# Start-up reschedule: convolution tiles 1, 2 and 3, attention chain, weight loads and mix clearing placed at new points across the engines

A Trainium2 kernel in raw Bass, reviewed for correctness before it was run.

## The reference

~~~python
import numpy as np
import jax
import jax.numpy as jnp
def _softmax(x, axis=-1):
    return jax.nn.softmax(x, axis=axis)
def _gelu(x):
    return jax.nn.gelu(x, approximate=True)
def _silu(x):
    return jax.nn.silu(x)
def _sigmoid(x):
    return jax.nn.sigmoid(x)
def _layernorm(x, axis=-1, eps=1e-05):
    m = jnp.mean(x, axis=axis, keepdims=True)
    v = jnp.var(x, axis=axis, keepdims=True)
    return (x - m) / jnp.sqrt(v + eps)
def _scatter_add(tgt, idx, src, axis=0):
    return tgt.at[idx].add(src)
def _segment_sum(src, seg, n):
    return jax.ops.segment_sum(src, seg, n)
kernel_name = 'mk_adaln_ffn_d2_seqx_r8_1f5007'
def setup_inputs(seed: int=0):
    np.random.seed(seed)
    _w = jnp.asarray
    def _rec_inputs():
        import jax
        import jax.numpy as jnp
        _rk = jax.random.key(seed)
        x = -0.000125 + 0.9999 * jax.random.normal(jax.random.fold_in(_rk, 1), (64, 32, 512), jnp.float32)
        _lenS = 32 - jax.random.randint(jax.random.fold_in(_rk, 7), (64,), 0, max(1, 32 // 4) + 1, jnp.int32)
        _lenS2 = 32 - jax.random.randint(jax.random.fold_in(_rk, 8), (64,), 0, max(1, 32 // 4) + 1, jnp.int32)
        cond_128 = 0.0061147 + 1.02565 * jax.random.normal(jax.random.fold_in(_rk, 11), (64, 128), jnp.float32)
        fside_S_0 = -0.022604 + 0.987366 * jax.random.normal(jax.random.fold_in(_rk, 12), (32,), jnp.float32)
        return (x, cond_128, fside_S_0)
    x, cond_128, fside_S_0 = _rec_inputs()
    def _L0_cond_setup():
        import jax, jax.numpy as jnp
        import numpy as np
        from jax import lax
        N, C_IN, L = (32, 32, 512)
        C_OUT, K, GROUPS = (32, 9, 4)
        C_DIM, PAD, STRIDE = (128, 4, 1)
        key = jax.random.key(seed)
        k1, k2, k3, k4, k5 = jax.random.split(key, 5)
        x = jax.random.normal(k1, (N, C_IN, L), dtype=jnp.float32)
        c = jax.random.normal(k2, (N, C_DIM), dtype=jnp.float32)
        weight = jax.random.normal(k3, (C_OUT, C_IN // GROUPS, K), dtype=jnp.float32)
        c_weight = jax.random.normal(k4, (C_OUT, C_DIM), dtype=jnp.float32)
        bias = jax.random.normal(k5, (C_OUT,), dtype=jnp.float32)
        return {'x': x, 'c': c, 'weight': weight, 'c_weight': c_weight, 'bias': bias}
    _L0_cond_all = _L0_cond_setup()
    _L0_cond_in = {k: v for k, v in _L0_cond_all.items() if k in ('weight', 'c_weight')}
    del _L0_cond_all
    def _L0_ffn_setup():
        import jax, jax.numpy as jnp
        import numpy as np
        QMAX = 127.0
        key = jax.random.key(seed)
        k1, k2 = jax.random.split(key)
        input_act = jax.random.normal(k1, (4, 256, 512), dtype=jnp.float32)
        weight = jax.random.normal(k2, (512, 512), dtype=jnp.float32) * 0.02
        return {'input_act': input_act, 'weight': weight}
    _L0_ffn_all = _L0_ffn_setup()
    _L0_ffn_in = {k: v for k, v in _L0_ffn_all.items() if k in ('weight',)}
    del _L0_ffn_all
    def _L1_cond_setup():
        import jax, jax.numpy as jnp
        import numpy as np
        K = 8
        T = 1.0
        D_EMBD = 128
        IN_C = 32
        OUT_C = 32
        BS = 32
        H = 512
        HID = 128
        key = jax.random.key(seed)
        ks = jax.random.split(key, 10)
        s = lambda fan_in: 1.0 / np.sqrt(fan_in)
        return {'x': jax.random.normal(ks[0], (BS, IN_C, H), dtype=jnp.float32), 'embedding': jax.random.normal(ks[1], (BS, D_EMBD), dtype=jnp.float32), 'W0': jax.random.normal(ks[2], (D_EMBD, HID), dtype=jnp.float32) * s(D_EMBD), 'b0': jnp.zeros((HID,), dtype=jnp.float32), 'W1': jax.random.normal(ks[3], (HID, HID), dtype=jnp.float32) * s(HID), 'b1': jnp.zeros((HID,), dtype=jnp.float32), 'W2': jax.random.normal(ks[4], (HID, K), dtype=jnp.float32) * s(HID), 'b2': jnp.zeros((K,), dtype=jnp.float32), 'weight': jax.random.normal(ks[5], (K, OUT_C, IN_C, 1), dtype=jnp.float32) * s(IN_C), 'bias_k': jax.random.normal(ks[6], (K, OUT_C), dtype=jnp.float32) * 0.1}
    _L1_cond_all = _L1_cond_setup()
    _L1_cond_in = {k: v for k, v in _L1_cond_all.items() if k in ('W0', 'b0', 'W1', 'b1', 'W2', 'b2', 'weight', 'bias_k')}
    del _L1_cond_all
    def _L1_ffn_setup():
        import jax, jax.numpy as jnp
        import numpy as np
        import math
        IN_DIM = 512
        FEATURES = 512
        BATCH, SEQ = (8, 256)
        key = jax.random.key(seed)
        kx, kk = jax.random.split(key)
        x = jax.random.normal(kx, (BATCH, SEQ, IN_DIM), dtype=jnp.float32)
        kernel = jax.random.randint(kk, (IN_DIM, FEATURES), 0, 2) > 0
        scale = jnp.asarray(1.0 / math.sqrt(IN_DIM), dtype=jnp.float32)
        return {'x': x, 'kernel': kernel, 'scale': scale}
    _L1_ffn_all = _L1_ffn_setup()
    _L1_ffn_in = {k: v for k, v in _L1_ffn_all.items() if k in ('kernel', 'scale')}
    del _L1_ffn_all
    return {'x': x, 'cond_128': cond_128, 'fside_S_0': fside_S_0, 'L0_cond_weight': _L0_cond_in['weight'], 'L0_cond_c_weight': _L0_cond_in['c_weight'], 'L0_ffn_weight': _L0_ffn_in['weight'], 'L1_cond_W0': _L1_cond_in['W0'], 'L1_cond_b0': _L1_cond_in['b0'], 'L1_cond_W1': _L1_cond_in['W1'], 'L1_cond_b1': _L1_cond_in['b1'], 'L1_cond_W2': _L1_cond_in['W2'], 'L1_cond_b2': _L1_cond_in['b2'], 'L1_cond_weight': _L1_cond_in['weight'], 'L1_cond_bias_k': _L1_cond_in['bias_k'], 'L1_ffn_kernel': _L1_ffn_in['kernel'], 'L1_ffn_scale': _L1_ffn_in['scale']}
def reference(x, cond_128, fside_S_0, L0_cond_weight, L0_cond_c_weight, L0_ffn_weight, L1_cond_W0, L1_cond_b0, L1_cond_W1, L1_cond_b1, L1_cond_W2, L1_cond_b2, L1_cond_weight, L1_cond_bias_k, L1_ffn_kernel, L1_ffn_scale):
    import jax
    import jax.numpy as jnp
    def _L0_cond_ref(x, c, weight, c_weight, bias):
        import jax, jax.numpy as jnp
        import numpy as np
        from jax import lax
        N, C_IN, L = (32, 32, 512)
        C_OUT, K, GROUPS = (32, 9, 4)
        C_DIM, PAD, STRIDE = (128, 4, 1)
        out = lax.conv_general_dilated(x, weight, window_strides=(STRIDE,), padding=[(PAD, PAD)], dimension_numbers=('NCH', 'OIH', 'NCH'), feature_group_count=GROUPS)
        ctx = jnp.einsum('nd,od->no', c, c_weight)
        out = out + ctx[:, :, None] + bias[None, :, None]
        return out
    def _L0_ffn_ref(input_act, weight):
        import jax, jax.numpy as jnp
        import numpy as np
        QMAX = 127.0
        w_scale = jnp.max(jnp.abs(weight), axis=-1, keepdims=True) / QMAX
        w_q = jnp.round(weight / w_scale).astype(jnp.int8)
        a_scale = jnp.max(jnp.abs(input_act), axis=-1, keepdims=True) / QMAX
        x_q = jnp.round(input_act / a_scale).astype(jnp.int8)
        acc = jnp.matmul(x_q.astype(jnp.int32), w_q.T.astype(jnp.int32))
        scale = a_scale * w_scale.T[None, :, :]
        out = (acc.astype(jnp.float32) * scale).astype(jnp.float16)
        return out
    def _L1_cond_ref(x, embedding, W0, b0, W1, b1, W2, b2, weight, bias_k):
        import jax, jax.numpy as jnp
        import numpy as np
        K = 8
        T = 1.0
        D_EMBD = 128
        IN_C = 32
        OUT_C = 32
        BS = 32
        H = 512
        HID = 128
        h = jax.nn.gelu(embedding @ W0 + b0, approximate=False)
        h = jax.nn.gelu(h @ W1 + b1, approximate=False)
        att = jax.nn.softmax((h @ W2 + b2) / T, axis=-1)
        agg_w = jnp.einsum('bk,koi->boi', att, weight[..., 0])
        agg_b = att @ bias_k
        out = jnp.einsum('boi,bih->boh', agg_w, x) + agg_b[:, :, None]
        return out
    def _L1_ffn_ref(x, kernel, scale):
        import jax, jax.numpy as jnp
        import numpy as np
        import math
        IN_DIM = 512
        FEATURES = 512
        BATCH, SEQ = (8, 256)
        w = kernel.astype(x.dtype) * 2.0 - 1.0
        return scale * jnp.einsum('bsi,if->bsf', x, w)
    x = x + _L0_ffn_ref(_L0_cond_ref(x, cond_128, L0_cond_weight, L0_cond_c_weight, fside_S_0), L0_ffn_weight)
    x = x + _L1_ffn_ref(_L1_cond_ref(x, cond_128, L1_cond_W0, L1_cond_b0, L1_cond_W1, L1_cond_b1, L1_cond_W2, L1_cond_b2, L1_cond_weight, L1_cond_bias_k), L1_ffn_kernel, L1_ffn_scale)
    return x
_drawn_inputs = setup_inputs
def setup_inputs(seed=0):
    import zlib
    import numpy as np
    out = dict(_drawn_inputs(seed))
    spreads = {'L1_cond_b0': (0.0, 0.606), 'L1_cond_b1': (0.0, 0.417), 'L1_cond_b2': (0.0, 0.332)}
    factors = {'L1_cond_bias_k': 8.0}
    for name, (base, spread) in spreads.items():
        noise = np.random.default_rng([zlib.crc32(name.encode()), seed]).standard_normal(out[name].shape)
        drawn = base * np.exp(spread * noise) if base else spread * noise
        out[name] = jnp.asarray(drawn.astype(out[name].dtype))
    for name, factor in factors.items():
        out[name] = (out[name] * factor).astype(out[name].dtype)
    return out
~~~

## The kernel before

This version passed the check below.

~~~python
from contextlib import ExitStack
import concourse.bass as bass
from concourse import mybir
P = 128
F32 = mybir.dt.float32
F32R = mybir.dt.float32r
F16 = mybir.dt.float16
U8 = mybir.dt.uint8
ALU = mybir.AluOpType
ACT = mybir.ActivationFunctionType
AX_X = mybir.AxisListType.X
QMAX = 127.0
HALF_BIAS = 1536.0
ROUND = 1.5 * 2.0 ** 23 + 0x6600
TINY = 1.2e-38
def adaln_ffn(nc, x, cond, fside, conv_w, cond_w, ffn0_w, w0, b0, w1, b1, w2, b2, mix_w, mix_b,
              ffn1_w, ffn1_scale, out):
    B, C, L = x.shape
    D = cond.shape[1]
    _, CG, TAPS = conv_w.shape
    G = C // CG
    NK = w2.shape[1]
    NB = P // C
    NT = B // NB
    LC = L // P
    JS = 3
    MS = TAPS // JS
    PAD = TAPS // 2
    XW = L + JS * (MS - 1)
    KC = JS * C
    OL = P // C
    OH = C // OL
    NQ = B * C // 512
    WARM = (8, 9)
    assert D == P and MS * JS == TAPS and KC + C == P and NT == 16 and OH * B <= 512 and NQ == 4
    x_rows = x.rearrange("b c l -> (b c) l")
    out_rows = out.rearrange("b c l -> (b c) l")
    with ExitStack() as ctx:
        def sb(name, shape, dt=F32):
            return ctx.enter_context(nc.sbuf_tensor(name, shape, dt))
        def sem(name):
            return ctx.enter_context(nc.semaphore(name))
        ident = sb("ident", [P, P])
        ident_h = sb("ident_h", [P, P], F16)
        ones = sb("ones", [P, P])
        ones_r = sb("ones_r", [2, P], F32R)
        half_col = sb("half_col", [P, 1])
        group_mask = sb("group_mask", [C, G])
        conv_raw = sb("conv_raw", [C, CG, TAPS])
        conv_spread = sb("conv_spread", [C, MS, JS, G, CG])
        conv_st = sb("conv_st", [P, MS - 1, C])
        conv_last = sb("conv_last", [P, 2, NB, C])
        bias_cb = sb("bias_cb", [P, B])
        fside_col = sb("fside_col", [P, 1])
        cond_raw = sb("cond_raw", [B, D])
        cond_w_raw = sb("cond_w_raw", [C, D])
        cond_T = sb("cond_T", [D, B + C])
        q_raw = sb("q_raw", [P, LC, L])
        q_round = sb("q_round", [P, LC, L])
        q_max = sb("q_max", [P, 3, LC])
        q_inv = sb("q_inv", [P, LC])
        wq = sb("wq", [P, LC, L], F16)
        w_scale = sb("w_scale", [P, L])
        w_diag = sb("w_diag", [P, LC, P])
        sign_raw = sb("sign_raw", [P, LC, L], U8)
        sign = sb("sign", [P, LC, L], F32R)
        scale_col = sb("scale_col", [P, 1])
        w0_sb = sb("w0_sb", [D, P])
        w1_sb = sb("w1_sb", [P, P])
        w2_sb = sb("w2_sb", [P, NK])
        b0_col = sb("b0_col", [P, 1])
        b1_col = sb("b1_col", [P, 1])
        b2_rows = sb("b2_rows", [B, NK])
        mixk = sb("mixk", [NK, C, C])
        mixb = sb("mixb", [NK, C])
        hid = sb("hid", [P, 2, B])
        att = sb("att", [B, 3, NK])
        att_s = sb("att_s", [B, 4])
        att_T = sb("att_T", [NK, B])
        aggb = sb("aggb", [B, 2, C], F32R)
        aggb_row = sb("aggb_row", [2, B * C], F32R)
        aggb_bc = sb("aggb_bc", [P, NT, P])
        mix = sb("mix", [P, NT, P])
        x3 = sb("x3", [P, 2, NB, XW])
        xr = sb("xr", [P, 2, L])
        row_max = sb("row_max", [P, 2])
        a_scale = sb("a_scale", [P, 2])
        a_floor = sb("a_floor", [P, 2])
        a_inv = sb("a_inv", [P, 2])
        rounded = sb("rounded", [P, 2, L])
        xq = sb("xq", [P, 2, LC, P], F16)
        delta = sb("delta", [P, 2, L], F16)
        x1 = sb("x1", [P, 3, L])
        z = sb("z", [P, 2, L])
        z_hi = sb("z_hi", [P, 2, L], F32R)
        z_lo = sb("z_lo", [P, 2, L], F32R)
        res = sb("res", [P, 2, L])
        ps = ctx.enter_context(nc.psum_tensor("ps", [P, 8, 512], F32))
        Y = [ps[:, 0, :], ps[:, 1, :]]
        TURN = [ps[:, 2, :], ps[:, 3, :]]
        ACC, FIN = ps[:, 4, :], ps[:, 6, :]
        Z = [ps[:, 5, :], ps[:, 7, :]]
        SMALL = Z[1]
        QTURN = [Z[0], FIN]
        BC = [FIN, Z[1]]
        warm_set = sem("warm_set"); pads_set = sem("pads_set"); quad_ones = [sem("quad_ones0"), sem("quad_ones1")]
        consts_set = sem("consts_set"); ident_part = sem("ident_part"); ident_ready = sem("ident_ready")
        ident_h_ready = sem("ident_h_ready"); mask_part = sem("mask_part"); mask_ready = sem("mask_ready")
        rows_zeroed = sem("rows_zeroed"); mix_zeroed = sem("mix_zeroed"); sign_ready = sem("sign_ready")
        cond_in = sem("cond_in"); conv_in = sem("conv_in"); fside_in = sem("fside_in")
        q_in = [sem("q_in0"), sem("q_in1")]; sign_in = sem("sign_in"); scale_in = sem("scale_in")
        w0_in = sem("w0_in"); mlp_in = sem("mlp_in"); mixk_in = sem("mixk_in")
        cond_turned = sem("cond_turned"); cond_copied = sem("cond_copied")
        spread_ready = sem("spread_ready"); conv_turned = sem("conv_turned"); conv_copied = sem("conv_copied")
        ctx_ready = sem("ctx_ready"); bias_copied = sem("bias_copied")
        h_mm = sem("h_mm"); h_ready = sem("h_ready")
        logits_mm = sem("logits_mm"); soft_step = sem("soft_step"); exp_ready = sem("exp_ready")
        att_ready = sem("att_ready"); att_turned = sem("att_turned"); att_copied = sem("att_copied")
        aggb_mm = sem("aggb_mm"); aggb_hi = sem("aggb_hi"); aggb_lo = sem("aggb_lo"); aggb_rows = sem("aggb_rows")
        agg_mm = sem("agg_mm"); agg_copied = sem("agg_copied"); bc_mm = sem("bc_mm"); bc_copied = sem("bc_copied")
        q_maxima = sem("q_maxima"); q_scales = sem("q_scales"); q_floored = sem("q_floored")
        q_inverted = sem("q_inverted"); q_rounded = sem("q_rounded"); q_turned = sem("q_turned")
        wq_ready = sem("wq_ready"); diag_ready = sem("diag_ready"); wsc_mm = sem("wsc_mm"); wsc_ready = sem("wsc_ready")
        x3_in = [sem("x3_in0"), sem("x3_in1")]
        xr_in = [sem("xr_in0"), sem("xr_in1")]
        stored = [sem("stored0"), sem("stored1")]
        bias_rows = sem("bias_rows"); conv_done = sem("conv_done"); max_done = sem("max_done")
        scale_part = sem("scale_part"); quant_done = sem("quant_done"); turn_done = sem("turn_done")
        xq_ready = sem("xq_ready"); ffn0_done = sem("ffn0_done"); delta_ready = sem("delta_ready")
        x1_ready = sem("x1_ready"); mix_done = sem("mix_done"); z_ready = sem("z_ready")
        hi_ready = sem("hi_ready"); lo_ready = sem("lo_ready"); ffn1_done = sem("ffn1_done")
        res_ready = sem("res_ready")
        def need(eng, s, value):
            if not isinstance(value, int) or value > 0:
                eng.wait_ge(s, value)
        def tile(k, off):
            return 2 * k + off, k + off // 2, off % 2
        def is_step(k, par, *numbers):
            return isinstance(k, int) and 2 * k + par in numbers
        def live(k, off):
            return not isinstance(k, int) or 0 <= 2 * k + off < NT
        def x1_slot(k, off):
            return x1[:, 2 if is_step(k, off, NT - 1) else off % 2, :]
        def steps(eng, lead, step, lags, last=NT):
            for i in range(2 * lead):
                step(i // 2, i % 2)
            with eng.Fori(lead, last // 2) as k:
                step(k, 0)
                step(k, 1)
            for i in range(last, NT + lags):
                step(i // 2, i % 2)
        def mix_block(b, ol):
            return mix[C * b:C * (b + 1), :, C * b + ol:C * (b + 1):OL]
        def agg_block(b, ol):
            return FIN[C * ol:C * (ol + 1), :].rearrange("p (o t b) -> p b t o", o=OH, b=NB)[:, b]
        block = ctx.enter_context(nc.Block())
        @block.sync
        def _(sp):
            sp.wait_ge(pads_set, 2)
            def step(k, par):
                if live(k, par):
                    t, half, s = tile(k, par)
                    need(sp, conv_done, t - 1)
                    for j in range(JS):
                        sp.dma_start(x3[C * j:C * j + C, s, :, PAD - j:PAD - j + L],
                                     x[bass.ds(NB * t, NB)].rearrange("b c l -> c b l")).then_inc(x3_in[s], 16)
                if live(k, par - 1):
                    t, half, s = tile(k, par - 1)
                    need(sp, x1_ready, t - 1)
                    sp.dma_start(xr[:, s, :], x_rows[bass.ds(P * t, P), :]).then_inc(xr_in[s], 16)
                if live(k, par - 5):
                    t, half, s = tile(k, par - 5)
                    sp.wait_ge(res_ready, t + 1)
                    sp.dma_start(out_rows[bass.ds(P * t, P), :], res[:, s, :]).then_inc(stored[s], 16)
            steps(sp, 3, step, 5)
            for s in range(2):
                sp.wait_ge(stored[s], 16 * (NT // 2))
        @block.tensor
        def _(pe):
            pe.wait_ge(warm_set, 1)
            for n in range(WARM[0]):
                pe.matmul(ACC[:, 0:P], ones[:], ones[:], start=True, stop=True)
            pe.wait_ge(ident_ready, 1)
            pe.wait_ge(cond_in, 32)
            pe.transpose(TURN[1][:, 0:B], cond_raw[:], ident[0:B, 0:B])
            pe.transpose(TURN[1][:, B:B + C], cond_w_raw[:], ident[0:C, 0:C]).then_inc(cond_turned, 1)
            pe.wait_ge(spread_ready, MS)
            for m in range(MS):
                mm = pe.transpose(TURN[0][0:KC, m * C:(m + 1) * C],
                                  conv_spread[:, m].rearrange("o j g c -> o (j g c)"), ident[0:C, 0:C])
            mm.then_inc(conv_turned, 1)
            for n in range(WARM[1]):
                pe.matmul(ACC[:, 0:P], ones[:], ones[:], start=True, stop=True)
            pe.wait_ge(cond_copied, 1)
            pe.matmul(SMALL[KC:P, 0:B], cond_T[:, B:B + C], cond_T[:, 0:B], start=True, stop=True).then_inc(ctx_ready, 1)
            pe.wait_ge(conv_copied, 2)
            pe.wait_ge(rows_zeroed, 1)
            pe.wait_ge(quad_ones[0], 1)
            def hidden1():
                pe.wait_ge(w0_in, 32)
                pe.matmul(ACC[:, 0:B], w0_sb[:], cond_T[:, 0:B], start=True, stop=True).then_inc(h_mm, 1)
            def hidden2():
                pe.wait_ge(h_ready, 1)
                pe.wait_ge(mlp_in, 64)
                pe.wait_ge(bias_copied, 1)
                pe.matmul(SMALL[:, 0:B], w1_sb[:], hid[:, 0, :], start=True, stop=True).then_inc(h_mm, 1)
            def ffn0_weights(a):
                pe.wait_ge(q_rounded, a + 1)
                need(pe, wq_ready, a - 1)
                for c in range(LC):
                    mm = pe.transpose(QTURN[a % 2].bitcast(F16)[:, P * c:P * (c + 1)],
                                      q_round[:, a, :].bitcast(F16)[:, 2 * P * c:2 * P * (c + 1):2], ident_h[:])
                mm.then_inc(q_turned, 1)
            def ffn0_scales():
                pe.wait_ge(diag_ready, LC)
                for a in range(LC):
                    mm = pe.matmul(ACC[:, P * a:P * (a + 1)], ones[:], w_diag[:, a, :], start=True, stop=True)
                mm.then_inc(wsc_mm, 1)
            def logits():
                pe.wait_ge(h_ready, 2)
                pe.matmul(SMALL[0:B, B:B + NK], hid[:, 1, :], w2_sb[:], start=True, stop=True).then_inc(logits_mm, 1)
            def attention():
                pe.wait_ge(att_ready, 1)
                pe.transpose(SMALL[0:NK, 0:B], att[:, 2, :], ident[0:B, 0:B]).then_inc(att_turned, 1)
                pe.wait_ge(att_copied, 1)
                pe.wait_ge(mixk_in, 32)
                pe.matmul(SMALL[0:B, 2 * B:2 * B + C], att_T[:], mixb[:], start=True, stop=True).then_inc(aggb_mm, 1)
            def mixing_weights():
                for h in range(OH):
                    mm = pe.matmul(FIN[:, B * h:B * (h + 1)],
                                   mixk[:, OL * h:OL * (h + 1), :].rearrange("k o c -> k (o c)"), att_T[:],
                                   start=True, stop=True)
                mm.then_inc(agg_mm, 1)
            def spread_bias(n):
                need(pe, bc_copied, n)
                for q in (n, n + 1):
                    pe.matmul(BC[q % 2], ones_r[:], aggb_row[:, 512 * q:512 * (q + 1)], start=True, stop=True)\
                      .then_inc(bc_mm, 1)
            def conv_tile(k, off):
                t, half, s = tile(k, off)
                pe.wait_ge(x3_in[s], 16 * JS * (half + 1))
                pe.wait_ge(bias_rows, t + 1)
                need(pe, quant_done, t - 1)
                for m in range(MS):
                    for b in range(NB):
                        w = conv_st[:, m, :] if m < MS - 1 else conv_last[:, s, b, :]
                        mm = pe.matmul(Y[s][C * b:C * (b + 1), :], w, x3[:, s, b, JS * m:JS * m + L],
                                       start=(m == 0), stop=(m == MS - 1), tile_position=(0, C * b))
                mm.then_inc(conv_done, 1)
            def turn_tile(k, off):
                t, half, s = tile(k, off)
                pe.wait_ge(quant_done, t + 1)
                for c in range(LC):
                    mm = pe.transpose(TURN[s].bitcast(F16)[:, P * c:P * (c + 1)],
                                      rounded[:, s, :].bitcast(F16)[:, 2 * P * c:2 * P * (c + 1):2], ident_h[:])
                mm.then_inc(turn_done, 1)
            def ffn0_tile(k, off):
                t, half, s = tile(k, off)
                pe.wait_ge(xq_ready, t + 1)
                need(pe, delta_ready, t)
                for c in range(LC):
                    mm = pe.matmul(ACC, xq[:, s, c, :], wq[:, c, :], start=(c == 0), stop=(c == LC - 1))
                mm.then_inc(ffn0_done, 1)
            def mix_tile(k, off):
                t, half, s = tile(k, off)
                pe.wait_ge(x1_ready, t + 1)
                need(pe, z_ready, t - 1)
                for c in range(LC):
                    mm = pe.matmul(Z[s][:, P * c:P * (c + 1)], x1_slot(k, off)[:, P * c:P * (c + 1)], mix[:, t, :],
                                   start=True, stop=True)
                mm.then_inc(mix_done, 1)
            def ffn1_tile(k, off):
                t, half, s = tile(k, off)
                pe.wait_ge(hi_ready, t + 1)
                need(pe, res_ready, t)
                for c in range(LC):
                    pe.matmul(FIN, z_hi[:, s, P * c:P * (c + 1)], sign[:, c, :], start=(c == 0), stop=False)
                pe.wait_ge(lo_ready, t + 1)
                for c in range(LC):
                    mm = pe.matmul(FIN, z_lo[:, s, P * c:P * (c + 1)], sign[:, c, :], start=False, stop=(c == LC - 1))
                mm.then_inc(ffn1_done, 1)
            def step(k, par):
                if is_step(k, par, 1):
                    pe.wait_ge(quad_ones[1], 1)
                if live(k, par):
                    conv_tile(k, par)
                if is_step(k, par, 0):
                    pe.wait_ge(ident_h_ready, 1)
                    hidden1()
                if is_step(k, par, 1):
                    hidden2()
                    ffn0_weights(0)
                    ffn0_weights(1)
                    ffn0_scales()
                    ffn0_weights(2)
                    ffn0_weights(3)
                    pe.wait_ge(wq_ready, LC)
                    pe.wait_ge(wsc_ready, 1)
                if is_step(k, par, 2):
                    attention()
                    mixing_weights()
                if is_step(k, par, 3):
                    spread_bias(2)
                if live(k, par - 1) and not is_step(k, par, NT):
                    ffn0_tile(k, par - 1)
                if is_step(k, par, 1):
                    logits()
                if is_step(k, par, 3):
                    pe.wait_ge(sign_ready, 1)
                    pe.wait_ge(bc_copied, NQ)
                if is_step(k, par, NT + 1):
                    mix_tile(k, par - 2)
                if live(k, par - 3):
                    ffn1_tile(k, par - 3)
                if live(k, par - 2) and not is_step(k, par, 2, NT, NT + 1):
                    mix_tile(k, par - 2)
                if live(k, par):
                    turn_tile(k, par)
                if is_step(k, par, 2):
                    pe.wait_ge(agg_copied, 2)
                    mix_tile(k, par - 2)
                    pe.wait_ge(aggb_rows, 32)
                    pe.wait_ge(consts_set, 2)
                    spread_bias(0)
                if is_step(k, par, NT - 1):
                    mix_tile(k, par - 1)
                    ffn0_tile(k, par)
            steps(pe, 2, step, 3, NT - 2)
        @block.vector
        def _(dve):
            for s in range(2):
                dve.memset(x3[0:KC, s, :, 0:PAD], 0.0)
                dve.memset(x3[0:KC, s, :, PAD - JS + 1 + L:XW], 0.0).then_inc(pads_set, 1)
            dve.memset(ones[:], 1.0).then_inc(warm_set, 1)
            dve.memset(ones_r[:].bitcast(F32), 1.0).then_inc(consts_set, 1)
            dve.memset(half_col[:], -HALF_BIAS).then_inc(consts_set, 1)
            dve.memset(x3[KC:P, 0], 1.0).then_inc(quad_ones[0], 1)
            dve.wait_ge(conv_in, 16)
            dve.wait_ge(mask_ready, 1)
            for m in range(MS):
                dve.tensor_tensor(conv_spread[:, m],
                                  conv_raw[:, :, JS * m:JS * (m + 1)].rearrange("o c j -> o j c").unsqueeze(2)
                                  .to_broadcast([C, JS, G, CG]),
                                  group_mask[:].unsqueeze(1).unsqueeze(3).to_broadcast([C, JS, G, CG]),
                                  ALU.mult).then_inc(spread_ready, 1)
            dve.wait_ge(cond_turned, 1)
            dve.tensor_copy(cond_T[:], TURN[1][:, 0:B + C]).then_inc(cond_copied, 1)
            dve.wait_ge(conv_turned, 1)
            dve.tensor_copy(conv_st[0:KC], TURN[0][0:KC, 0:(MS - 1) * C].rearrange("p (m o) -> p m o", m=MS - 1))\
               .then_inc(conv_copied, 1)
            dve.tensor_copy(conv_last[0:KC].rearrange("p s b o -> p (s b) o"),
                            TURN[0][0:KC, (MS - 1) * C:MS * C].unsqueeze(1).to_broadcast([KC, 2 * NB, C]))\
               .then_inc(conv_copied, 1)
            dve.wait_ge(ctx_ready, 1)
            dve.wait_ge(fside_in, 16)
            dve.tensor_scalar(bias_cb[KC:P, :], SMALL[KC:P, 0:B], fside_col[KC:P, 0:1], None, ALU.add)\
               .then_inc(bias_copied, 1)
            for a in range(LC):
                dve.wait_ge(q_in[a // 2], 16)
                dve.tensor_reduce(q_max[:, 0, a:a + 1], q_raw[:, a, :], AX_X, ALU.max, apply_absolute_value=True)\
                   .then_inc(q_maxima, 1)
            dve.wait_ge(q_maxima, LC)
            dve.tensor_scalar(q_max[:, 2, :], q_max[:, 0, :], 1.0 / QMAX, TINY, ALU.mult, ALU.max).then_inc(q_floored, 1)
            dve.tensor_scalar(q_max[:, 1, :], q_max[:, 0, :], 1.0 / QMAX, None, ALU.mult).then_inc(q_scales, 1)
            dve.wait_ge(q_floored, 1)
            dve.reciprocal(q_inv[:], q_max[:, 2, :]).then_inc(q_inverted, 1)
            def ffn0_weights():
                dve.wait_ge(q_inverted, 1)
                for a in range(LC):
                    dve.tensor_scalar(q_round[:, a, :], q_raw[:, a, :], q_inv[:, a:a + 1], ROUND, ALU.mult, ALU.add)\
                       .then_inc(q_rounded, 1)
            def ffn0_scales():
                dve.wait_ge(wsc_mm, 1)
                dve.tensor_copy(w_scale[:], ACC).then_inc(wsc_ready, 1)
            def softmax():
                dve.wait_ge(logits_mm, 1)
                dve.wait_ge(mlp_in, 64)
                dve.tensor_tensor(att[:, 0, :], SMALL[0:B, B:B + NK], b2_rows[:], ALU.add).then_inc(soft_step, 1)
                dve.wait_ge(soft_step, 1)
                dve.tensor_reduce(att_s[:, 0:1], att[:, 0, :], AX_X, ALU.max).then_inc(soft_step, 1)
                dve.wait_ge(soft_step, 2)
                dve.tensor_scalar(att_s[:, 1:2], att_s[:, 0:1], -1.0, None, ALU.mult).then_inc(soft_step, 1)
                dve.wait_ge(exp_ready, 1)
                dve.reciprocal(att_s[:, 3:4], att_s[:, 2:3]).then_inc(soft_step, 1)
                dve.wait_ge(soft_step, 4)
                dve.tensor_scalar(att[:, 2, :], att[:, 1, :], att_s[:, 3:4], None, ALU.mult).then_inc(att_ready, 1)
            def mixing_weights():
                dve.wait_ge(att_turned, 1)
                dve.tensor_copy(att_T[:], SMALL[0:NK, 0:B]).then_inc(att_copied, 1)
                dve.wait_ge(aggb_mm, 1)
                dve.tensor_copy(aggb[:, 0, :], SMALL[0:B, 2 * B:2 * B + C]).then_inc(aggb_hi, 1)
                dve.wait_ge(aggb_hi, 1)
                dve.tensor_tensor(aggb[:, 1, :], SMALL[0:B, 2 * B:2 * B + C], aggb[:, 0, :].bitcast(F32), ALU.subtract)\
                   .then_inc(aggb_lo, 1)
                dve.wait_ge(mix_zeroed, 1)
                dve.wait_ge(agg_mm, 1)
                for ol in range(OL // 2, OL):
                    for b in range(NB):
                        last = dve.tensor_copy(mix_block(b, ol), agg_block(b, ol))
                last.then_inc(agg_copied, 1)
            def quantise(k, off):
                t, half, s = tile(k, off)
                dve.wait_ge(conv_done, t + 1)
                dve.tensor_reduce(row_max[:, s:s + 1], Y[s], AX_X, ALU.max, apply_absolute_value=True)\
                   .then_inc(max_done, 1)
                dve.wait_ge(max_done, t + 1)
                dve.tensor_scalar(a_floor[:, s:s + 1], row_max[:, s:s + 1], 1.0 / QMAX, TINY, ALU.mult, ALU.max)\
                   .then_inc(scale_part, 1)
                dve.tensor_scalar(a_scale[:, s:s + 1], row_max[:, s:s + 1], 1.0 / QMAX, None, ALU.mult)\
                   .then_inc(scale_part, 1)
                dve.wait_ge(scale_part, 3 * t + 1)
                dve.reciprocal(a_inv[:, s:s + 1], a_floor[:, s:s + 1]).then_inc(scale_part, 1)
                need(dve, turn_done, t - 1)
                dve.wait_ge(scale_part, 3 * t + 3)
                dve.tensor_scalar(rounded[:, s, :], Y[s], a_inv[:, s:s + 1], ROUND, ALU.mult, ALU.add)\
                   .then_inc(quant_done, 1)
            def dequantise(k, off):
                t, half, s = tile(k, off)
                dve.wait_ge(ffn0_done, t + 1)
                need(dve, x1_ready, t - 1)
                dve.scalar_tensor_tensor(out=delta[:, s, :], in0=ACC, scalar=a_scale[:, s:s + 1],
                                         in1=w_scale[:], op0=ALU.mult, op1=ALU.mult).then_inc(delta_ready, 1)
            def result(k, off):
                t, half, s = tile(k, off)
                dve.wait_ge(ffn1_done, t + 1)
                need(dve, stored[s], 16 * half)
                dve.scalar_tensor_tensor(out=res[:, s, :], in0=FIN, scalar=scale_col[:, 0:1],
                                         in1=x1_slot(k, off), op0=ALU.mult, op1=ALU.add).then_inc(res_ready, 1)
            def mix_bias(k, off):
                t, half, s = tile(k, off)
                dve.wait_ge(mix_done, t + 1)
                need(dve, lo_ready, t - 1)
                dve.tensor_tensor(z[:, s, :].rearrange("p (c r) -> p c r", c=LC),
                                  Z[s].rearrange("p (c r) -> p c r", c=LC),
                                  aggb_bc[:, bass.ds(t, 1), :].to_broadcast([P, LC, P]), ALU.add).then_inc(z_ready, 1)
            def step(k, par):
                if live(k, par):
                    quantise(k, par)
                if is_step(k, par, 0):
                    ffn0_weights()
                if is_step(k, par, 1):
                    ffn0_scales()
                if is_step(k, par, 2):
                    mixing_weights()
                if is_step(k, par, NT, NT + 1):
                    mix_bias(k, par - 2)
                if live(k, par - 1):
                    dequantise(k, par - 1)
                if is_step(k, par, 1):
                    softmax()
                if is_step(k, par, 3):
                    dve.wait_ge(scale_in, 16)
                if live(k, par - 3):
                    result(k, par - 3)
                if is_step(k, par, 2):
                    dve.wait_ge(bc_copied, 1)
                if is_step(k, par, 3):
                    dve.wait_ge(bc_copied, NQ)
                if live(k, par - 2) and not is_step(k, par, NT, NT + 1):
                    mix_bias(k, par - 2)
            steps(dve, 2, step, 3)
        @block.scalar
        def _(act):
            act.dma_start(conv_raw[:], conv_w).then_inc(conv_in, 16)
            act.dma_start(cond_raw[:], cond).then_inc(cond_in, 16)
            act.dma_start(cond_w_raw[:], cond_w).then_inc(cond_in, 16)
            act.dma_start(fside_col[KC:P, :], fside.rearrange("(c a) -> c a", a=1)).then_inc(fside_in, 16)
            for h in range(2):
                act.dma_start(q_raw[:, 2 * h:2 * h + 2, :],
                              ffn0_w.rearrange("(a p) l -> p a l", p=P)[:, 2 * h:2 * h + 2, :]).then_inc(q_in[h], 16)
            act.dma_start(w1_sb[:], w1).then_inc(mlp_in, 16)
            act.dma_start(b1_col[:], b1.rearrange("(c a) -> c a", a=1)).then_inc(mlp_in, 16)
            act.dma_start(w2_sb[:], w2).then_inc(mlp_in, 16)
            act.dma_start(b2_rows[:], b2.partition_broadcast(B)).then_inc(mlp_in, 16)
            act.wait_ge(consts_set, 2)
            def hidden(n, product, bias_col):
                act.wait_ge(h_mm, n + 1)
                act.activation(hid[:, n, :], product, ACT.Gelu, bias=bias_col).then_inc(h_ready, 1)
            def ffn0_weights():
                for a in range(LC):
                    act.wait_ge(q_turned, a + 1)
                    act.activation(wq[:, :, P * a:P * (a + 1)],
                                   QTURN[a % 2].bitcast(F16)[:, 0:L].rearrange("p (c f) -> p c f", c=LC),
                                   ACT.Identity, bias=half_col[:, 0:1]).then_inc(wq_ready, 1)
            def mixing_weights():
                act.wait_ge(soft_step, 3)
                act.activation(att[:, 1, :], att[:, 0, :], ACT.Exp, bias=att_s[:, 1:2],
                               accum_out=att_s[:, 2:3]).then_inc(exp_ready, 1)
                act.wait_ge(aggb_lo, 1)
                for h in range(2):
                    act.dma_start(aggb_row[h:h + 1, :].bitcast(F32).rearrange("a (b o) -> a b o", b=B),
                                  aggb[:, h, :].bitcast(F32)).then_inc(aggb_rows, 16)
                act.wait_ge(mix_zeroed, 1)
                act.wait_ge(agg_mm, 1)
                for ol in range(OL // 2):
                    for b in range(NB):
                        last = act.activation(mix_block(b, ol), agg_block(b, ol), ACT.Copy)
                last.then_inc(agg_copied, 1)
            def spread_bias(n):
                for q in (n, n + 1):
                    act.wait_ge(bc_mm, q + 1)
                    act.activation(aggb_bc[:, NT // NQ * q:NT // NQ * (q + 1), :].rearrange("p t r -> p (t r)"),
                                   BC[q % 2], ACT.Copy).then_inc(bc_copied, 1)
            def high_part(k, off):
                t, half, s = tile(k, off)
                act.wait_ge(z_ready, t + 1)
                need(act, ffn1_done, t - 1)
                act.activation(z_hi[:, s, :], z[:, s, :], ACT.Copy).then_inc(hi_ready, 1)
            def quantised(k, off):
                t, half, s = tile(k, off)
                act.wait_ge(turn_done, t + 1)
                need(act, ffn0_done, t - 1)
                act.activation(xq[:, s].rearrange("p c r -> p (c r)"), TURN[s].bitcast(F16)[:, 0:L],
                               ACT.Identity, bias=half_col[:, 0:1]).then_inc(xq_ready, 1)
            def step(k, par):
                if is_step(k, par, 0):
                    act.wait_ge(w0_in, 32)
                    hidden(0, ACC[:, 0:B], b0_col[:, 0:1])
                if is_step(k, par, 1):
                    act.wait_ge(mlp_in, 64)
                    hidden(1, SMALL[:, 0:B], b1_col[:, 0:1])
                    ffn0_weights()
                if is_step(k, par, 2):
                    mixing_weights()
                if is_step(k, par, 3):
                    spread_bias(2)
                if live(k, par - 2) and not is_step(k, par, 2):
                    high_part(k, par - 2)
                if live(k, par):
                    quantised(k, par)
                if is_step(k, par, 2):
                    spread_bias(0)
                    high_part(k, par - 2)
            steps(act, 2, step, 3)
        @block.gpsimd
        def _(pool):
            nc.gpsimd.memset(ident[:], 0.0).then_inc(ident_part, 1)
            pool.wait_ge(ident_part, 1)
            nc.gpsimd.affine_select(out=ident[:], in_=ident[:], compare_op=ALU.not_equal, fill=1.0, base=0,
                                    pattern=[[-1, P]], channel_multiplier=1).then_inc(ident_ready, 1)
            pool.wait_ge(ident_ready, 1)
            nc.gpsimd.memset(group_mask[:], 1.0).then_inc(mask_part, 1)
            pool.wait_ge(mask_part, 1)
            nc.gpsimd.affine_select(out=group_mask[:], in_=group_mask[:], compare_op=ALU.is_ge, fill=0.0, base=0,
                                    pattern=[[-CG, G]], channel_multiplier=1).then_inc(mask_part, 1)
            pool.wait_ge(mask_part, 2)
            nc.gpsimd.affine_select(out=group_mask[:], in_=group_mask[:], compare_op=ALU.is_ge, fill=0.0,
                                    base=CG - 1, pattern=[[CG, G]], channel_multiplier=-1).then_inc(mask_ready, 1)
            pool.wait_ge(mask_ready, 1)
            nc.gpsimd.memset(conv_st[KC:P], 0.0).then_inc(rows_zeroed, 1)
            pool.wait_ge(rows_zeroed, 1)
            pool.dma_start(w0_sb[:], w0).then_inc(w0_in, 16)
            pool.dma_start(b0_col[:], b0.rearrange("(c a) -> c a", a=1)).then_inc(w0_in, 16)
            nc.gpsimd.tensor_copy(ident_h[:], ident[:]).then_inc(ident_h_ready, 1)
            pool.wait_ge(ident_h_ready, 1)
            nc.gpsimd.memset(x3[KC:P, 1], 1.0).then_inc(quad_ones[1], 1)
            pool.wait_ge(quad_ones[1], 1)
            nc.gpsimd.memset(mix[:], 0.0).then_inc(mix_zeroed, 1)
            pool.wait_ge(mix_zeroed, 1)
            def layer0_weights():
                pool.wait_ge(bias_rows, 2)
                pool.wait_ge(q_scales, 1)
                for a in range(LC):
                    nc.gpsimd.tensor_scalar(w_diag[:, a, :], ident[:], q_max[:, 1, a:a + 1], None, ALU.mult)\
                      .then_inc(diag_ready, 1)
                pool.dma_start(mixk[:], mix_w).then_inc(mixk_in, 16)
                pool.dma_start(mixb[:], mix_b).then_inc(mixk_in, 16)
                pool.dma_start(sign_raw[:], ffn1_w.rearrange("(a p) f -> p a f", p=P)).then_inc(sign_in, 16)
                pool.dma_start(scale_col[:], ffn1_scale.partition_broadcast(P)).then_inc(scale_in, 16)
                pool.wait_ge(diag_ready, LC)
            def layer1_weights():
                pool.wait_ge(sign_in, 16)
                nc.gpsimd.tensor_scalar(sign[:], sign_raw[:], 2.0, -1.0, ALU.mult, ALU.add).then_inc(sign_ready, 1)
                pool.wait_ge(sign_ready, 1)
            def step(k, par):
                if live(k, par):
                    t, half, s = tile(k, par)
                    if is_step(k, par, 0):
                        pool.wait_ge(bias_copied, 1)
                    need(pool, conv_done, t - 1)
                    need(pool, x1_ready, t - 2)
                    need(pool, lo_ready, t - 3)
                    nc.gpsimd.tensor_tensor(conv_last[KC:P, s],
                                            bias_cb[KC:P, bass.ds(NB * t, NB)].unsqueeze(2).to_broadcast([C, NB, C]),
                                            ident[KC:P, KC:P].unsqueeze(1).to_broadcast([C, NB, C]), ALU.mult)\
                              .then_inc(bias_rows, 1)
                if is_step(k, par, 1):
                    layer0_weights()
                    layer1_weights()
                if live(k, par - 2):
                    t, half, s = tile(k, par - 2)
                    pool.wait_ge(delta_ready, t + 1)
                    pool.wait_ge(xr_in[s], 16 * (half + 1))
                    if not is_step(k, par - 2, NT - 1):
                        need(pool, res_ready, t - 1)
                    pool.wait_ge(bias_rows, min(t + 3, NT) if isinstance(t, int) else t + 3)
                    nc.gpsimd.tensor_tensor(x1_slot(k, par - 2), xr[:, s, :], delta[:, s, :], ALU.add)\
                              .then_inc(x1_ready, 1)
                if live(k, par - 3):
                    t, half, s = tile(k, par - 3)
                    pool.wait_ge(hi_ready, t + 1)
                    nc.gpsimd.tensor_tensor(z_lo[:, s, :], z[:, s, :], z_hi[:, s, :].bitcast(F32), ALU.subtract)\
                              .then_inc(lo_ready, 1)
            steps(pool, 2, step, 3)
_INS = ['x', 'cond_128', 'fside_S_0', 'L0_cond_weight', 'L0_cond_c_weight', 'L0_ffn_weight', 'L1_cond_W0',
        'L1_cond_b0', 'L1_cond_W1', 'L1_cond_b1', 'L1_cond_W2', 'L1_cond_b2', 'L1_cond_weight',
        'L1_cond_bias_k', 'L1_ffn_kernel', 'L1_ffn_scale']
def kernel(**inputs):
    import numpy as _np
    import concourse.bacc as _bacc
    from concourse import mybir as _mybir
    from concourse.bass_utils import run_bass_kernel_spmd as _run
    nc = _bacc.Bacc("TRN2", target_bir_lowering=False, num_devices=1)
    arrays, args = {}, []
    for name in _INS:
        a = _np.ascontiguousarray(inputs[name])
        if name == 'L1_ffn_scale':
            a = a.reshape(1)
        if name == 'L1_cond_weight':
            a = a.reshape(a.shape[:3])
        arrays[f"in_{name}_dram"] = a
        args.append(nc.dram_tensor(f"in_{name}_dram", a.shape, _mybir.dt.from_np(a.dtype), kind="ExternalInput").ap())
    out = nc.dram_tensor("out_0_dram", arrays["in_x_dram"].shape, _mybir.dt.float32, kind="ExternalOutput").ap()
    adaln_ffn(nc, *args, out)
    r = _run(nc, [arrays], core_ids=[0])
    return r.results[0]["out_0_dram"]
~~~

## The change

The change shortens the start-up of the pipeline before its steady loop. The tensor engine issues the convolutions of tiles 1, 2 and 3 ahead of their usual steps, logits and softmax move up within step 1, and the attention transpose moves up into step 1, so waits on one engine are filled with work on another. The late weight loads move from the GpSimd DMA queue to the scalar engine's queue. GpSimd clears `mix` after the first two bias rows and expands the sign weights after the first residual sum. The context product also goes ahead of a shorter second warm-up burst.

~~~diff
--- before.py
+++ after.py
@@ -30,9 +30,9 @@
     KC = JS * C
     OL = P // C
     OH = C // OL
     NQ = B * C // 512
-    WARM = (8, 9)
+    WARM = (8, 5)
     assert D == P and MS * JS == TAPS and KC + C == P and NT == 16 and OH * B <= 512 and NQ == 4
     x_rows = x.rearrange("b c l -> (b c) l")
     out_rows = out.rearrange("b c l -> (b c) l")
     with ExitStack() as ctx:
@@ -188,12 +188,12 @@
             for m in range(MS):
                 mm = pe.transpose(TURN[0][0:KC, m * C:(m + 1) * C],
                                   conv_spread[:, m].rearrange("o j g c -> o (j g c)"), ident[0:C, 0:C])
             mm.then_inc(conv_turned, 1)
+            pe.wait_ge(cond_copied, 1)
+            pe.matmul(SMALL[KC:P, 0:B], cond_T[:, B:B + C], cond_T[:, 0:B], start=True, stop=True).then_inc(ctx_ready, 1)
             for n in range(WARM[1]):
                 pe.matmul(ACC[:, 0:P], ones[:], ones[:], start=True, stop=True)
-            pe.wait_ge(cond_copied, 1)
-            pe.matmul(SMALL[KC:P, 0:B], cond_T[:, B:B + C], cond_T[:, 0:B], start=True, stop=True).then_inc(ctx_ready, 1)
             pe.wait_ge(conv_copied, 2)
             pe.wait_ge(rows_zeroed, 1)
             pe.wait_ge(quad_ones[0], 1)
             def hidden1():
@@ -221,8 +221,9 @@
                 pe.matmul(SMALL[0:B, B:B + NK], hid[:, 1, :], w2_sb[:], start=True, stop=True).then_inc(logits_mm, 1)
             def attention():
                 pe.wait_ge(att_ready, 1)
                 pe.transpose(SMALL[0:NK, 0:B], att[:, 2, :], ident[0:B, 0:B]).then_inc(att_turned, 1)
+            def mixed_bias():
                 pe.wait_ge(att_copied, 1)
                 pe.wait_ge(mixk_in, 32)
                 pe.matmul(SMALL[0:B, 2 * B:2 * B + C], att_T[:], mixb[:], start=True, stop=True).then_inc(aggb_mm, 1)
             def mixing_weights():
@@ -279,33 +280,34 @@
                 for c in range(LC):
                     mm = pe.matmul(FIN, z_lo[:, s, P * c:P * (c + 1)], sign[:, c, :], start=False, stop=(c == LC - 1))
                 mm.then_inc(ffn1_done, 1)
             def step(k, par):
-                if is_step(k, par, 1):
-                    pe.wait_ge(quad_ones[1], 1)
-                if live(k, par):
+                if live(k, par) and not is_step(k, par, 1, 2, 3):
                     conv_tile(k, par)
                 if is_step(k, par, 0):
+                    hidden1()
+                    pe.wait_ge(quad_ones[1], 1)
+                    conv_tile(0, 1)
                     pe.wait_ge(ident_h_ready, 1)
-                    hidden1()
                 if is_step(k, par, 1):
                     hidden2()
                     ffn0_weights(0)
                     ffn0_weights(1)
                     ffn0_scales()
+                    logits()
                     ffn0_weights(2)
                     ffn0_weights(3)
+                    conv_tile(1, 0)
+                    attention()
                     pe.wait_ge(wq_ready, LC)
                     pe.wait_ge(wsc_ready, 1)
                 if is_step(k, par, 2):
-                    attention()
+                    mixed_bias()
                     mixing_weights()
                 if is_step(k, par, 3):
                     spread_bias(2)
                 if live(k, par - 1) and not is_step(k, par, NT):
                     ffn0_tile(k, par - 1)
-                if is_step(k, par, 1):
-                    logits()
                 if is_step(k, par, 3):
                     pe.wait_ge(sign_ready, 1)
                     pe.wait_ge(bc_copied, NQ)
                 if is_step(k, par, NT + 1):
@@ -316,8 +318,9 @@
                     mix_tile(k, par - 2)
                 if live(k, par):
                     turn_tile(k, par)
                 if is_step(k, par, 2):
+                    conv_tile(1, 1)
                     pe.wait_ge(agg_copied, 2)
                     mix_tile(k, par - 2)
                     pe.wait_ge(aggb_rows, 32)
                     pe.wait_ge(consts_set, 2)
@@ -383,11 +386,11 @@
                 dve.wait_ge(exp_ready, 1)
                 dve.reciprocal(att_s[:, 3:4], att_s[:, 2:3]).then_inc(soft_step, 1)
                 dve.wait_ge(soft_step, 4)
                 dve.tensor_scalar(att[:, 2, :], att[:, 1, :], att_s[:, 3:4], None, ALU.mult).then_inc(att_ready, 1)
-            def mixing_weights():
                 dve.wait_ge(att_turned, 1)
                 dve.tensor_copy(att_T[:], SMALL[0:NK, 0:B]).then_inc(att_copied, 1)
+            def mixing_weights():
                 dve.wait_ge(aggb_mm, 1)
                 dve.tensor_copy(aggb[:, 0, :], SMALL[0:B, 2 * B:2 * B + C]).then_inc(aggb_hi, 1)
                 dve.wait_ge(aggb_hi, 1)
                 dve.tensor_tensor(aggb[:, 1, :], SMALL[0:B, 2 * B:2 * B + C], aggb[:, 0, :].bitcast(F32), ALU.subtract)\
@@ -439,16 +442,15 @@
                 if is_step(k, par, 0):
                     ffn0_weights()
                 if is_step(k, par, 1):
                     ffn0_scales()
+                    softmax()
                 if is_step(k, par, 2):
                     mixing_weights()
                 if is_step(k, par, NT, NT + 1):
                     mix_bias(k, par - 2)
                 if live(k, par - 1):
                     dequantise(k, par - 1)
-                if is_step(k, par, 1):
-                    softmax()
                 if is_step(k, par, 3):
                     dve.wait_ge(scale_in, 16)
                 if live(k, par - 3):
                     result(k, par - 3)
@@ -471,8 +473,12 @@
             act.dma_start(w1_sb[:], w1).then_inc(mlp_in, 16)
             act.dma_start(b1_col[:], b1.rearrange("(c a) -> c a", a=1)).then_inc(mlp_in, 16)
             act.dma_start(w2_sb[:], w2).then_inc(mlp_in, 16)
             act.dma_start(b2_rows[:], b2.partition_broadcast(B)).then_inc(mlp_in, 16)
+            act.dma_start(mixk[:], mix_w).then_inc(mixk_in, 16)
+            act.dma_start(mixb[:], mix_b).then_inc(mixk_in, 16)
+            act.dma_start(sign_raw[:], ffn1_w.rearrange("(a p) f -> p a f", p=P)).then_inc(sign_in, 16)
+            act.dma_start(scale_col[:], ffn1_scale.partition_broadcast(P)).then_inc(scale_in, 16)
             act.wait_ge(consts_set, 2)
             def hidden(n, product, bias_col):
                 act.wait_ge(h_mm, n + 1)
                 act.activation(hid[:, n, :], product, ACT.Gelu, bias=bias_col).then_inc(h_ready, 1)
@@ -481,12 +487,13 @@
                     act.wait_ge(q_turned, a + 1)
                     act.activation(wq[:, :, P * a:P * (a + 1)],
                                    QTURN[a % 2].bitcast(F16)[:, 0:L].rearrange("p (c f) -> p c f", c=LC),
                                    ACT.Identity, bias=half_col[:, 0:1]).then_inc(wq_ready, 1)
-            def mixing_weights():
+            def exponentials():
                 act.wait_ge(soft_step, 3)
                 act.activation(att[:, 1, :], att[:, 0, :], ACT.Exp, bias=att_s[:, 1:2],
                                accum_out=att_s[:, 2:3]).then_inc(exp_ready, 1)
+            def mixing_weights():
                 act.wait_ge(aggb_lo, 1)
                 for h in range(2):
                     act.dma_start(aggb_row[h:h + 1, :].bitcast(F32).rearrange("a (b o) -> a b o", b=B),
                                   aggb[:, h, :].bitcast(F32)).then_inc(aggb_rows, 16)
@@ -519,8 +526,9 @@
                 if is_step(k, par, 1):
                     act.wait_ge(mlp_in, 64)
                     hidden(1, SMALL[:, 0:B], b1_col[:, 0:1])
                     ffn0_weights()
+                    exponentials()
                 if is_step(k, par, 2):
                     mixing_weights()
                 if is_step(k, par, 3):
                     spread_bias(2)
@@ -554,22 +562,19 @@
             nc.gpsimd.tensor_copy(ident_h[:], ident[:]).then_inc(ident_h_ready, 1)
             pool.wait_ge(ident_h_ready, 1)
             nc.gpsimd.memset(x3[KC:P, 1], 1.0).then_inc(quad_ones[1], 1)
             pool.wait_ge(quad_ones[1], 1)
-            nc.gpsimd.memset(mix[:], 0.0).then_inc(mix_zeroed, 1)
-            pool.wait_ge(mix_zeroed, 1)
             def layer0_weights():
                 pool.wait_ge(bias_rows, 2)
+                nc.gpsimd.memset(mix[:], 0.0).then_inc(mix_zeroed, 1)
+                pool.wait_ge(mix_zeroed, 1)
                 pool.wait_ge(q_scales, 1)
                 for a in range(LC):
                     nc.gpsimd.tensor_scalar(w_diag[:, a, :], ident[:], q_max[:, 1, a:a + 1], None, ALU.mult)\
                       .then_inc(diag_ready, 1)
-                pool.dma_start(mixk[:], mix_w).then_inc(mixk_in, 16)
-                pool.dma_start(mixb[:], mix_b).then_inc(mixk_in, 16)
-                pool.dma_start(sign_raw[:], ffn1_w.rearrange("(a p) f -> p a f", p=P)).then_inc(sign_in, 16)
-                pool.dma_start(scale_col[:], ffn1_scale.partition_broadcast(P)).then_inc(scale_in, 16)
                 pool.wait_ge(diag_ready, LC)
             def layer1_weights():
+                pool.wait_ge(x1_ready, 1)
                 pool.wait_ge(sign_in, 16)
                 nc.gpsimd.tensor_scalar(sign[:], sign_raw[:], 2.0, -1.0, ALU.mult, ALU.add).then_inc(sign_ready, 1)
                 pool.wait_ge(sign_ready, 1)
             def step(k, par):
@@ -585,9 +590,8 @@
                                             ident[KC:P, KC:P].unsqueeze(1).to_broadcast([C, NB, C]), ALU.mult)\
                               .then_inc(bias_rows, 1)
                 if is_step(k, par, 1):
                     layer0_weights()
-                    layer1_weights()
                 if live(k, par - 2):
                     t, half, s = tile(k, par - 2)
                     pool.wait_ge(delta_ready, t + 1)
                     pool.wait_ge(xr_in[s], 16 * (half + 1))
@@ -595,8 +599,10 @@
                         need(pool, res_ready, t - 1)
                     pool.wait_ge(bias_rows, min(t + 3, NT) if isinstance(t, int) else t + 3)
                     nc.gpsimd.tensor_tensor(x1_slot(k, par - 2), xr[:, s, :], delta[:, s, :], ALU.add)\
                               .then_inc(x1_ready, 1)
+                if is_step(k, par, 2):
+                    layer1_weights()
                 if live(k, par - 3):
                     t, half, s = tile(k, par - 3)
                     pool.wait_ge(hi_ready, t + 1)
                     nc.gpsimd.tensor_tensor(z_lo[:, s, :], z[:, s, :], z_hi[:, s, :].bitcast(F32), ALU.subtract)\
~~~

## The check

The check is the build for the chip, then a run in the instruction-level simulator with its race detector on. The run must end, and the outputs must be finite and agree with the reference within bounds. The ways it can end:

A. it passes
B. a data race: two accesses to the same memory (SBUF, PSUM or DRAM) that nothing orders, a PSUM bank conflict among them
C. a semaphore race: a wait that different increments can meet, or an increment or clear that is not ordered with a wait and can change what the wait sees
D. deadlock or hang: instructions wait on each other for ever, whether the build finds the cycle, the simulator stops, or the run times out
E. NaN or inf turns up in an output or on the way
F. wrong values: finite, but they differ from the reference by more than the check allows
G. a read of memory that was never written or still holds another tile's data, or an access out of bounds
H. the build refuses the kernel: no space, an operand or instruction that the hardware rules do not allow, or a check of the builder such as low-precision accumulation
I. the chip stops the program with an error

## The review, before the run

The steady loop is untouched, because `is_step` is false for a loop variable. Only the prologue and steps 0 to 3 need tracing.

**Deadlock: the largest risk, since order changed on every engine but sync.**
- PE step 0 runs conv 0, `hidden1`, conv 1, turn 0. Conv 1 needs `bias_rows` 2. Pool gives that at the head of step 1, where `conv_done` is needed at 0 only.
- PE step 1 runs `hidden2`, weights 0 and 1, scales, `logits`, weights 2 and 3, conv 2, `attention`, ffn0 0, turn 1.
  - Conv 2 needs `bias_rows` 3, `quant_done` 1 and `x3_in[0]` 96. Pool writes that row before it waits on `delta_ready`. SP loads x3 for tile 2 after `conv_done` 1.
  - `attention` needs `att_ready`. DVE has passed `conv_done` 2, `wsc_mm` and `logits_mm`, all issued earlier by PE. ACT reaches `exponentials()` after `q_turned` 4, also earlier.
  - DVE then waits `att_turned` before dequantising tile 0. PE posts it before ffn0 tile 0, so there is no cycle.
- PE step 2 calls `conv_tile(1, 1)`, which needs `bias_rows` 4, and this place deserves the least trust. Pool gets there only after x1 tile 0 (`delta_ready` 1, from DVE step 1 after ffn0 tile 0 in PE step 1) and `layer1_weights` (`sign_in`, an ACT DMA issued at the start). Its own needs are `conv_done` 2 and `x1_ready` 1. None of these depends on later PE work.
- SP step 3 issues x3 tile 3 before its wait for `x1_ready` 1.
- PE then waits `agg_copied` 2. DVE gets there after quantise 2 (`conv_done` 3, posted in step 1). ACT gets there after `aggb_lo`. Both have `mix_zeroed` from Pool step 1.
- PE step 3 waits `sign_ready`, posted in Pool step 2. Its `lo_ready` 1 comes in Pool step 3 after x1 tile 1, which needs `delta_ready` 2 from DVE step 2.

**Counts.** `conv_done` still rises in tile order 0, 1, 2, 3, so SP, DVE and Pool thresholds keep their meaning. `mixk_in` gets two increments of 16 against a wait of 32; `sign_in` and `scale_in` get one each.

**PSUM.**
- Bank 7 (`SMALL`): context, then `bias_copied`; hidden2, then `h_ready` 2 in `logits`; logits, then `att_ready`; transpose, then `att_copied` in `mixed_bias`. DVE's two bias reads end at `aggb_lo`, before the `aggb_rows` DMAs that `spread_bias(0)` waits for.
- Bank 4 (`ACC`): hidden1 is read before `h_ready` 1. Scales are read before `wsc_ready`, still waited ahead of ffn0 tile 0.
- Banks 0 and 1: conv 2 waits `quant_done` 1 and conv 3 waits 2.
- Banks 2 and 3: turn 2 follows `xq_ready` 1, turn 3 follows 2; first uses follow `conv_copied` 2 and `cond_copied`.
- Banks 5 and 6: `wq_ready` 4 precedes the mixing product and mix tile 0. ACT and DVE read FIN in different quadrants, as before.

**SBUF.**
- `conv_last[KC:P, s]` is rewritten only after `conv_done` t−1, so early convolutions do not expose it.
- `x3[KC:P, 1]` is covered by the `quad_ones[1]` wait just before `conv_tile(0, 1)`.
- `ident_h_ready` is waited after conv 1 but before turn 0, its first user.
- `mix` is cleared in Pool step 1. Both copying engines wait `mix_zeroed`, and PE reads it after `agg_copied` 2, which carries that order.
- DVE's read of `w_scale` after its own write is ordered through `wsc_ready`, PE and `ffn0_done`.
- `sign_raw`, `mixk`, `mixb` and `scale_col` have no earlier user, and every reader waits on its load.

**Build rules.** The Trainium skill's DMA page says a casting DMA must come from GpSimd, and these loads now come from ACT. Three are fp32 to fp32. `sign_raw` is U8 and the source is a boolean array typed by `dt.from_np`; a mapping to uint8 means no cast. This mapping is the one fact the code does not show. The partition broadcast form was already used on ACT for `b2`.

**Numerics.** Every product, rounding constant and operand is unchanged. The five warm-up products in ACC are never read.

A 90%, B 3%, C 1%, D 2%, E 0.5%, F 1%, G 0.5%, H 1.5%, I 0.5%.

Forecast: A

## The result

The version passed the check.

## Which parts matter

Each of these was run through the same check:

- the change without its part at lines 443 to 475 (from `if is_step(k, par, 2):`) of the kernel before: deadlocked ("DeadlockException: Deadlock detected! / simulate(): machine quiescent with 11 timeline(s) still parked — deadlock: /   core 0 I-1006: parked on SemWait { wait: SyncWait { sync_type: semaphore, id: 170, ant_name: Some("delta_ready"), wait_mode: sem_ge_imm, wait_value: Some(1), wait_reg: None }, receive_overhead_ns: 8 }")
- the change without its part at lines 558 to 599 (from `nc.gpsimd.memset(mix[:], 0.0).then_inc(mix_zeroed, 1)`) of the kernel before: failed with a data race ("RaceCondition: Single-core race (core 0) / WRITE(mixk) without proper synchronization with prior op WRITE(mixk) that updates mixk_in to 16, but this WRITE only waited on mixk_in >= 0. Both are SDMA packets (numbered per (queue, engine) ring, over the whole run, in the order their producers registered them): prior is packets on HWDGE queue of Activation (qActDynamicHW) engines 0,1,2,3,4,5,6,7 (#10 on engine 0); current is packets on SWDGE queue 0 (qPoolDynamic) engines 0,1,2,3,4,5,6,7 (#2 on engine 0): different DMA queues, and nothing but a waited semaph")

## Why

The reordering changes when work is issued, but no wait ends up depending on work that its own engine issues later. The tightest place is step 1, and one left-out run tests it.

**Softmax against the first dequantisation.** In the tensor engine's step 1, the code order is `attention()`, then `ffn0_tile(k, par - 1)` for tile 0. The first waits with `pe.wait_ge(att_ready, 1)`; the second posts `ffn0_done`. In the vector engine's step 1 the order is now `ffn0_scales()`, `softmax()`, then `dequantise(k, par - 1)`. So `att_ready` is posted before the vector engine waits for `ffn0_done`, and no cycle forms.

Without the part of the change at lines 443 to 475, `softmax()` stays behind `dequantise`:
- The vector engine reaches its wait for `ffn0_done` 1 first, and its post of `att_ready` comes after it.
- The tensor engine reaches its wait for `att_ready` 1 first, and its post of `ffn0_done` comes after it.
- Each waits for the other. GpSimd, in its step 2, waits with `pool.wait_ge(delta_ready, t + 1)` for t = 0, and dequantise 0 is what would post it.

The tool's printed line, parked on `delta_ready` with `wait_value: Some(1)`, fits that chain.

That left-out part also holds the four new loads on the scalar queue, so the run removed two things. Missing loads alone would stop other waits: `pe.wait_ge(mixk_in, 32)` in `mixed_bias()` and `pool.wait_ge(sign_in, 16)`. Both stand after the point that yields `delta_ready` 1, so the printed wait points at the softmax order. Neither half was run alone.

**The transposed attention.** The vector engine now also waits for `att_turned` inside `softmax()`, before dequantise 0. The tensor engine posts it in `attention()`, ahead of `ffn0_tile`. `exponentials()` sits in the scalar engine's step 1 before `quantised`. Left in step 2, it would come after `quantised` for tile 1, whose `turn_done` 2 follows `attention()`; that would be another cycle (not run).

**One loader for each buffer.** `mixk`, `mixb`, `sign_raw` and `scale_col` are now loaded only by the scalar queue. Without the part at lines 558 to 599, GpSimd still loads them too. The tool reports `WRITE(mixk) without proper synchronization with prior op WRITE(mixk) that updates mixk_in to 16`, from two DMA queues. This shows that the removal on GpSimd belongs with the addition on the scalar queue. It says nothing separate about moving the `mix` clear or `layer1_weights()`.

**Early convolutions.** `conv_tile(1, 1)` in step 2 waits for `bias_rows` 4. GpSimd writes that row in step 3, after x1 of tile 0 and `layer1_weights()`. Those need `delta_ready` 1, which follows `ffn0_tile` of tile 0 in the tensor engine's step 1, and the sign load issued at the start. `conv_done` still rises in tile order, so all its thresholds keep their meaning.

`layer1_weights()` now begins with `pool.wait_ge(x1_ready, 1)`, which GpSimd itself posts just above it in step 2. Calling it from step 1 with that wait would park GpSimd on its own later work (not run).

**Reused memory.** `logits()` writes bank 7 after `h_ready` 2. The attention transpose follows `att_ready`, and the bias product follows `att_copied`. `mix` is cleared before `mix_zeroed`, which both copying engines wait for.

The runs do not settle how much time the change saves, or whether the shorter warm-up matters. How the boolean input's dtype maps is not printed, though the build accepted the load from the scalar queue.

## On a chip

No chip run is shown. The Trainium skill's PSUM page says that two engines on one bank and quadrant at once raise an error, while different quadrants of one bank ran clean; the code has the scalar and vector engines read `FIN` in separate quadrants, which rests on that. The effect of the shorter warm-up on speed is also open.

## The review in hindsight

The forecast was right. The deciding step was the walk through step 1: "DVE then waits `att_turned` before dequantising tile 0. PE posts it before ffn0 tile 0, so there is no cycle." The deadlock with `softmax()` back behind `dequantise` fits this: by the code that order alone closes a cycle, though the run also lacked the four loads.

The review named `conv_tile(1, 1)` as the place that deserves least trust. Its reasoning there holds, but the left-out run points to the step 1 attention chain as a place where one misplaced call stops the machine. It also checked that each moved buffer has no earlier user and that `mixk_in` gets two increments of 16. That count rests on GpSimd's copies of the loads being gone; the run that kept them raced on `mixk`. Its doubt about the U8 load was fairly marked as something the code does not show.

## What to carry to other kernels

When a wait on one engine moves earlier, list what that engine posts after the wait, then check that the engine supplying it needs none of those posts first, directly or through a third engine. Here moving `attention()` ahead of `ffn0_tile` required moving `softmax()` ahead of `dequantise`, and the run without that part, which also lacked the four loads, deadlocked. When a load moves to another DMA queue, remove the old one in the same change: two queues writing one buffer are a race when no wait orders one write after the other.
